# A change to a kernel

A Trainium2 kernel in raw Bass. Each change is traced through the code before it is run; then its result is given, and at the end why.

## The inputs

The reference program's inputs, by name, type and shape:

~~~text
x: float32 [8, 512, 256]
ctx_1024: float32 [8, 512, 256]
g_xattn: float32 [2]
g_ffn: float32 [2]
L0_xattn_Wq: float32 [256, 256]
L0_xattn_bq: float32 [256]
L0_xattn_Wk: float32 [256, 256]
L0_xattn_bk: float32 [256]
L0_xattn_Wv: float32 [256, 256]
L0_xattn_bv: float32 [256]
L0_xattn_Wo: float32 [256, 256]
L0_xattn_bo: float32 [256]
L0_ffn_w_gate: float32 [704, 256]
L0_ffn_w_up: float32 [704, 256]
L0_ffn_w_down: float32 [256, 704]
L1_xattn_Wq: float32 [256, 256]
L1_xattn_bq: float32 [256]
L1_xattn_Wk: float32 [256, 256]
L1_xattn_bk: float32 [256]
L1_xattn_Wv: float32 [256, 256]
L1_xattn_bv: float32 [256]
L1_xattn_ln_gamma: float32 [256]
L1_xattn_ln_beta: float32 [256]
L1_ffn_weight: float32 [256, 256]
L1_ffn_bias: float32 [256]
~~~

## The kernel

This version passes the check below. Parts that the changes do not touch are left out, as marked.

~~~python
import numpy as np
from contextlib import ExitStack
import concourse.bass as bass
from concourse import mybir
F32 = mybir.dt.float32
F16 = mybir.dt.float16
BF16 = mybir.dt.bfloat16
U32 = mybir.dt.uint32
ALU = mybir.AluOpType
ACT = mybir.ActivationFunctionType
AX_X = mybir.AxisListType.X
P = 128
B, T, D = 8, 512, 256
H, DK = 16, 16
F = 704
KEEP = int(T * 0.9)
DROP = T - KEEP
TT = T // P
# ... lines 19 to 22 left out
NEG = -1.0e30
# ... lines 24 to 32 left out
        self.sem, self.n = sem, 0
    def up(self):
        self.n += 1
        return self.sem, 1
    def now(self):
        return self.sem, self.n
class Mem:
    def __init__(self, nc, ctx, whole):
        self.nc, self.ctx, self.whole = nc, ctx, whole
    def sb(self, name, shape, dt=F32):
        return self.ctx.enter_context(self.nc.sbuf_tensor(name, shape, dt))
    def two(self, name, shape, dt=F32):
        return [self.sb(f"{name}{n}", shape, dt) for n in range(2)]
    def ps(self, name, shape, dt=F32):
        return self.ctx.enter_context(self.nc.psum_tensor(name, shape, dt))
    def sem(self, name):
        return self.whole.enter_context(self.nc.semaphore("s_" + name))
class Weights:
    def __init__(self, m):
        self.ident = m.sb("ident", [P, P])
        self.ident16 = m.sb("ident16", [P, P], F16)
        self.wo = m.sb("wo", [P, DC, D])
        self.rows = m.sb("rows", [P, 7, D])
# ... lines 56 to 85 left out
def build(nc, a, out):
    with ExitStack() as ctx:
        scr = Scratch(nc)
# ... lines 89 to 95 left out
def prepare(nc, whole, a, w, ey):
    with ExitStack() as ctx:
# ... lines 98 to 106 left out
        bank = [m.ps(f"pp{n}", [P, 512]) for n in range(4)]
        s_w, s_vec = m.sem("w_load"), m.sem("vec_load")
        s_set, s_const = m.sem("const_set"), m.sem("const")
# ... lines 110 to 115 left out
        def _(e):
# ... lines 117 to 120 left out
            for n, name in enumerate(["L0_xattn_bq", "L0_xattn_bk"]):
                e.dma_start(brow[:, n], a[name].unsqueeze(0)).then_inc(s_vec, 16)
# ... lines 123 to 125 left out
            for n, name in enumerate(["L0_xattn_bv", "L1_xattn_bv", "L0_xattn_bo", "L1_xattn_ln_gamma",
                                      "L1_xattn_ln_beta"]):
                e.dma_start(w.rows[:, n], a[name].partition_broadcast(P)).then_inc(s_vec, 16)
            e.dma_start(w.rows[:, B8], a["L1_ffn_bias"].partition_broadcast(P)).then_inc(s_vec, 16)
# ... lines 130 to 135 left out
        def _(e):
            e.memset(w.ident[:, :], 0.0).then_inc(s_set, 1)
            e.memset(w.ident16[:, :], 0.0).then_inc(s_set, 1)
            e.memset(ones[:, :], 1.0).then_inc(s_set, 1)
            e.memset(ey.blk[:, :], 0.25).then_inc(s_set, 1)
            e.wait_ge(s_set, 4)
# ... lines 142 to 145 left out
            e.affine_select(out=bv, in_=bv, compare_op=ALU.is_ge, fill=0.0, base=0,
                            pattern=[[-DK, P // DK], [0, DK]], channel_multiplier=1).then_inc(s_const, 1)
            e.wait_ge(s_const, 3)
            e.affine_select(out=bv, in_=bv, compare_op=ALU.is_ge, fill=0.0, base=DK - 1,
                            pattern=[[DK, P // DK], [0, DK]], channel_multiplier=-1).then_inc(s_const, 1)
# ... lines 151 to 181 left out
        def _(e):
            for n in range(6):
# ... lines 184 to 189 left out
                dst = w.wo[:, :, :] if n == WO else ey.wt[:, n]
# ... lines 191 to 199 left out
        def _(e):
# ... lines 201 to 210 left out
            for c in range(DC):
                e.tensor_scalar(w8q[:, c], w8n[:, c], m8[:, c, 2:3], ROUND, ALU.mult, ALU.add).then_inc(*dv.up())
                e.tensor_scalar(diag[:, c], w.ident[:, :], m8[:, c, 1:2], None, ALU.mult).then_inc(*dv.up())
            e.wait_ge(*dv.now())
            e.tensor_scalar(w8q[:, :, :], w8q[:, :, :], ROUND, 127.0, ALU.subtract, ALU.min).then_inc(*dv.up())
# ... lines 216 to 231 left out
            e.tensor_scalar(w.rows[:, WS8], bank[3][:, 0:D], w.gate[:, 3:4], None, ALU.mult)
            e.wait_ge(s_cols, 1)
            e.tensor_scalar(ey.cols[:, 0], bank[0][:, 0:DC], 0.25, None, ALU.mult)
            e.tensor_copy(ey.cols[:, 1], bank[0][:, DC:2 * DC])
class Fp4Weights:
    def __init__(self, m, a, w, bank):
        self.a, self.w, self.bank = a, w, bank
        self.gn, self.dn = m.sb("gn", [P, 2 * FC, D]), m.sb("dn", [P, DC, F])
        self.q, self.mag = m.two("fq", [P, FC * D]), m.two("fm", [P, FC * D])
        self.grid = m.sb("fg", [P, FC * D], BF16)
        n = (2 * FC * D + DC * F) // FB
        self.top, self.inv, self.sc, self.hi, self.lo = (m.sb(f"fs{k}", [P, n]) for k in range(5))
        self.ghl, self.dhl = m.sb("ghl", [P, 2, 2 * FC, D], F16), m.sb("dhl", [P, 2, DC, F], F16)
        self.s_zero, self.s_load = m.sem("fp4_zero"), m.sem("fp4_load")
# ... lines 246 to 250 left out
    def third(self, k):
        c = slice(k * FC, k * FC + FC)
        if k < 2:
            x, parts = self.gn[:, c], (self.ghl[:, 0, c], self.ghl[:, 1, c])
        else:
            x, parts = self.dn[:, :, :], (self.dhl[:, 0], self.dhl[:, 1])
        x = blocks(x)
        return x, [blocks(y) for y in parts], k * FC * D // FB, x.shape[1]
    def temps(self, k, nb):
        return [t[:, 0:nb * FB].rearrange("p (n d) -> p n d", d=FB) for t in (self.q[k % 2], self.mag[k % 2], self.grid)]
    def load(self, e):
        a = self.a
        e.wait_ge(self.s_zero, 2)
# ... lines 264 to 268 left out
    def scales(self, e):
        dv = self.dve
        e.wait_ge(self.s_load, 16 * 5)
        n = 0
        for x in (self.gn[:, :, :], self.dn[:, :, :]):
            x = blocks(x)
            s = slice(n, n + x.shape[1])
            n += x.shape[1]
            e.tensor_reduce(self.top[:, s], x, AX_X, ALU.max, apply_absolute_value=True).then_inc(*dv.up())
        s = slice(0, n)
        e.wait_ge(*dv.now())
        e.tensor_scalar(self.sc[:, s], self.top[:, s], 1.0 / 6.0, 1e-12, ALU.mult, ALU.max).then_inc(*dv.up())
        e.tensor_scalar(self.top[:, s], self.top[:, s], W_LIFT / 6.0, 1e-12 * W_LIFT, ALU.mult, ALU.max).then_inc(*dv.up())
        e.wait_ge(*dv.now())
        e.reciprocal(self.inv[:, s], self.sc[:, s]).then_inc(*dv.up())
        e.tensor_scalar(self.hi[:, s].bitcast(U32), self.top[:, s].bitcast(U32), 0xFFFFC000, None,
                        ALU.bitwise_and).then_inc(*dv.up())
        e.wait_ge(*dv.now())
        e.tensor_tensor(self.lo[:, s], self.top[:, s], self.hi[:, s], ALU.subtract).then_inc(self.s_scales, 1)
    def round(self, e, k):
        dv = self.dve
# ... lines 290 to 301 left out
    def split(self, e):
        po = self.pool
        for n in (FC - 1, 2 * FC - 1):
            e.memset(self.gn[:, n], 0.0).then_inc(self.s_zero, 1)
        for k in range(3):
# ... lines 307 to 311 left out
            e.tensor_tensor(grid, q, mag, ALU.subtract).then_inc(*po.up())
# ... lines 313 to 319 left out
    def transposes(self, e):
        ident16, bank = self.w.ident16, self.bank
        e.wait_ge(self.s_split, 3)
        n = 0
        for part in range(2):
            for ic in range(DC):
                for g in range(2):
                    self.free(e, n)
                    for c in range(FC):
                        k = P if c < FC - 1 else FL
                        ins = e.transpose(bank[n % 4][:, c * P:c * P + k],
                                          self.ghl[0:k, part, g * FC + c, ic * P:ic * P + P], ident16[0:k, 0:k])
                    ins.then_inc(self.s_turned, 1)
                    n += 1
        for part in range(2):
            for h in range(2):
                self.free(e, n)
                for c in range(3 * h, 3 * h + 3):
                    k = P if c < FC - 1 else FL
                    for oc in range(DC):
                        o = (c - 3 * h) * D + oc * P
                        ins = e.transpose(bank[n % 4][0:k, o:o + P], self.dhl[:, part, oc, c * P:c * P + k],
                                          ident16[:, :])
                ins.then_inc(self.s_turned, 1)
                n += 1
    def copies(self, e, odd):
        bank, wgu, wdn = self.bank, self.w.wgu, self.w.wdn
        done = self.s_odd if odd else self.s_even
        def copy(dst, src):
            return e.tensor_copy(dst, src) if odd else e.activation(dst, src, ACT.Copy)
        n = 0
        for part in range(2):
            for ic in range(DC):
                for g in range(2):
                    if n % 2 == odd:
                        e.wait_ge(self.s_turned, n + 1)
                        copy(wgu[:, ic, part, g * F:g * F + F], bank[n % 4][:, 0:F]).then_inc(done, 1)
                    n += 1
        for part in range(2):
            for h in range(2):
                if n % 2 == odd:
                    e.wait_ge(self.s_turned, n + 1)
                    full = 3 if h == 0 else 2
                    ins = copy(wdn[:, 3 * h:3 * h + full, part],
                               bank[n % 4][:, 0:full * D].rearrange("p (c n) -> p c n", c=full))
                    if h == 1:
                        ins = copy(wdn[0:FL, FC - 1, part], bank[n % 4][0:FL, 2 * D:3 * D])
                    ins.then_inc(done, 1)
                n += 1
def project(nc, whole, a, w, ey, scr):
    wt, cols, rows, ident = ey.wt, ey.cols, w.rows, w.ident
    with ExitStack() as ctx:
        m = Mem(nc, ctx, whole)
        st, mv = m.two("st", [P, TT, 6]), m.two("mv", [P, TT, 2])
        ve, rs, tmp = m.two("ve", [P, TT]), m.two("rs", [P, TT]), m.two("tmp", [P, TT])
        tl = m.two("tl", [P, TT])
        xn = m.two("xn", [P, TT, D])
        xT, cT = m.two("xT", [P, DC, T]), m.two("cT", [P, DC, T])
        q_p, k_p = m.two("q_p", [P, 2, DC, T], F16), m.two("k_p", [P, 2, DC, T], F16)
        v_s, m_s = m.two("v_s", [P, TT, D]), m.two("m_s", [P, DC * D + D])
        gram, x1, rb = m.two("gram", [P, DC, D]), m.two("x1", [P, DC, D]), m.two("rb", [P, D])
        c1, c1w = m.two("c1", [P, DC]), m.two("c1w", [P, DC, P])
        kvt, kvs = m.two("kvt", [P, DC, P]), m.two("kvs", [P, DC, P])
        ones = m.sb("ones_c", [P, P])
        psT = m.ps("psT", [P, 2, 512])
        psE = m.ps("psE", [P, 2, 512])
        psP = m.ps("psP", [P, 4, 512])
        fp4 = Fp4Weights(m, a, w, [x[:, n].bitcast(F16) for x in (psT, psE) for n in range(2)])
# ... lines 388 to 399 left out
        def _(e):
            def store(b):
                p = b % 2
                e.wait_ge(s_dve_q, b + 1)
                for n in range(3):
                    e.dma_start(scr.q[b].rearrange("c w d h t -> w (d h) c t")[n], q_p[p][:, n // 2]).then_inc(s_out[p], 16)
                e.wait_ge(s_dve_k, b + 1)
                for n in range(3):
                    e.dma_start(scr.k[b].rearrange("c w d h t -> w (d h) c t")[n], k_p[p][:, n % 2]).then_inc(s_out[p], 16)
                e.wait_ge(s_dve_v, b + 1)
                e.dma_start(scr.v[b], v_s[p][:, :, :]).then_inc(s_out[p], 16)
            def store_m(b):
                e.wait_ge(s_dve_m, b + 1)
                e.wait_ge(s_act_m, b + 1)
                e.dma_start(scr.m[b], m_s[b % 2][:, :]).then_inc(s_out_m[b % 2], 16)
            fp4.load(e)
            for b in range(B):
# ... lines 417 to 420 left out
                store(b)
# ... lines 422 to 431 left out
        def _(e):
            def transposes(src):
                for c in range(DC):
                    for t in range(TT):
                        ins = e.transpose(psT[:, c, t * P:t * P + P], src[:, t, c * P:c * P + P], ident[:, :])
                return ins
            def into(bank, n, src):
                for oc in range(DC):
                    for ic in range(DC):
                        ins = e.matmul(psP[:, bank + oc], wt[:, n, ic, oc * P:oc * P + P], src[:, ic],
# ... lines 442 to 475 left out
            for b in range(B):
# ... lines 477 to 495 left out
                for t in range(TT):
# ... lines 497 to 501 left out
                for ic in range(DC):
                    for t in range(TT):
                        ins = e.matmul(psP[:, 2, ic * D:ic * D + D], ey.c_in[p][:, t, ic * P:ic * P + P],
                                       ey.c_in[p][:, t], start=(t == 0), stop=(t == TT - 1))
# ... lines 506 to 513 left out
        def _(e):
# ... lines 515 to 517 left out
            def norm(b):
                p = b % 2
                e.wait_ge(ey.s_x[p], 16 * (b // 2 + 1))
                for t in range(TT):
                    e.bn_stats(st[p][:, t], ey.x_in[p][:, t]).then_inc(*dv.up())
                e.wait_ge(*dv.now())
                for t in range(TT):
                    e.bn_aggr(mv[p][:, t], st[p][:, t]).then_inc(*dv.up())
# ... lines 526 to 528 left out
                y, v, t = rs[p][:, :], ve[p][:, :], tmp[p][:, :]
# ... lines 530 to 539 left out
                for t in range(TT):
                    ins = e.tensor_scalar(xn[p][:, t], ey.x_in[p][:, t], mv[p][:, t, 0:1], rs[p][:, t:t + 1],
                                          ALU.subtract, ALU.mult)
                ins.then_inc(s_dve_xn, 1)
            def parts(dst, bank, bias):
                for c in range(DC):
                    ins = e.scalar_tensor_tensor(out=dst[:, 1, c], in0=psP[:, bank + c], scalar=bias[:, c:c + 1],
                                                 in1=dst[:, 0, c], op0=ALU.add, op1=ALU.subtract)
                return ins
            def matrix_rb(b):
                p = b % 2
                e.wait_ge(s_pe_x1, b + 1)
                for c in range(DC):
                    e.scalar_tensor_tensor(out=x1[p][:, c], in0=rows[:, BV1], scalar=c1[p][:, c:c + 1],
                                           in1=psE[:, 0, c * D:c * D + D], op0=ALU.mult, op1=ALU.add)
                e.scalar_tensor_tensor(out=rb[p][:, :], in0=rows[:, BV1], scalar=float(T), in1=psE[:, 1, 0:D],
                                       op0=ALU.mult, op1=ALU.add).then_inc(s_dve_rb, 1)
            def matrix_kv(b):
# ... lines 558 to 565 left out
                e.tensor_tensor(kvs[p][:, :, :], kvt[p][:, :, :],
                                ey.blk[:, :].unsqueeze(1).to_broadcast([P, DC, P]), ALU.mult).then_inc(s_dve_kv, 1)
# ... lines 568 to 574 left out
            for b in range(B):
# ... lines 576 to 585 left out
                parts(q_p[p], 0, cols[:, 0]).then_inc(s_dve_q, 1)
# ... lines 587 to 589 left out
                parts(k_p[p], 2, cols[:, 1]).then_inc(s_dve_k, 1)
# ... lines 591 to 593 left out
                e.tensor_tensor(v_s[p][:, :, :], psP[:, 0:2].rearrange("p a (b n) -> p (a b) n", b=2),
                                rows[:, BV].unsqueeze(1).to_broadcast([P, TT, D]), ALU.add).then_inc(s_dve_v, 1)
# ... lines 596 to 604 left out
                    fp4.scales(e)
                if b == 1:
                    fp4.round(e, 0)
            matrix_rb(B - 1)
            matrix_kv(B - 1)
            matrix_m(B - 1)
            fp4.copies(e, 1)
        @block.scalar
        def _(e):
            e.preload_act_table_set("natural_log_exp_and_others")
            def guess(b):
                p = b % 2
                e.wait_ge(s_dve_var, b + 1)
                e.activation(tl[p][:, :], ve[p][:, :], ACT.Ln).then_inc(s_act_ln, 1)
                e.wait_ge(s_act_ln, b + 1)
                e.activation(rs[p][:, :], tl[p][:, :], ACT.Exp, scale=-0.5).then_inc(s_act_rs, 1)
            def matrix(b):
                p = b % 2
                if b >= 2:
                    e.wait_ge(s_out_m[p], 16 * (b // 2))
                e.wait_ge(s_pe_m, b + 1)
                e.activation(m_s[p][:, 0:DC * D], psE[:, 0], ACT.Copy).then_inc(s_act_m, 1)
            guess(0)
            for b in range(B):
                p = b % 2
                if b >= 2:
                    e.wait_ge(s_out[p], 16 * 7 * (b // 2))
                e.wait_ge(s_pe_xT, b + 1)
                e.activation(xT[p][:, :, :], psT[:, :], ACT.Copy).then_inc(s_act_xT, 1)
                e.wait_ge(s_pe_cT, b + 1)
                if b >= 2:
                    e.wait_ge(s_dve_m, b - 1)
                for c in range(DC):
                    ins = e.activation(cT[p][:, c], psT[:, c], ACT.Copy, accum_out=c1[p][:, c:c + 1])
                ins.then_inc(s_act_cT, 1)
                e.wait_ge(s_pe_q, b + 1)
                for c in range(DC):
                    ins = e.activation(q_p[p][:, 0, c], psP[:, c], ACT.Identity, bias=cols[:, 0, c:c + 1])
                ins.then_inc(s_act_q, 1)
                e.wait_ge(s_pe_k, b + 1)
                for c in range(DC):
                    ins = e.activation(k_p[p][:, 0, c], psP[:, 2 + c], ACT.Identity, bias=cols[:, 1, c:c + 1])
                ins.then_inc(s_act_k, 1)
                if b:
                    matrix(b - 1)
                if b + 1 < B:
                    guess(b + 1)
                e.wait_ge(s_pe_gram, b + 1)
                e.activation(gram[p][:, :, :].rearrange("p c n -> p (c n)"), psP[:, 2], ACT.Copy).then_inc(s_act_gram, 1)
            matrix(B - 1)
            fp4.copies(e, 0)
        @block.gpsimd
# ... lines 657 to 706 stand in the diff
            return n if 0 <= n < count else None
        def half(z):
            u, k = z // HALVES, z % HALVES
            return u, k // 2 % TT, k // (2 * TT) * 2 + k % 2
        def starts(z, at):
            return within((z - at) // HALVES, UNITS) if (z - at) % HALVES == 0 else None
# ... lines 713 to 785 stand in the diff
            def column_sums(g):
                u, n = g // GROUPS, g % GROUPS
                e.wait_ge(s_recip, g + 1)
                if n == 0:
                    e.wait_ge(s_rank, u)
                for j in range(4):
                    e.matmul(ps_c[32 * j:32 * j + 32, :], rz[:, n % TT, n // TT, j], ea[g % RING][:, j],
                             start=(n == 0), stop=(n == GROUPS - 1)).then_inc(s_colsum, 1)
            def values(g):
                u, n = g // GROUPS, g % GROUPS
# ... lines 796 to 831 stand in the diff
                        column_sums(g)
                else:
# ... lines 834 to 880 stand in the diff
                    e.tensor_scalar(rank[:, :], ps_c[:, ::-1], -1.0, None, ALU.mult).then_inc(s_rank, 1)
                    e.wait_ge(s_rank, u + 1)
                elif n <= 2 * ROUNDS and n % 2:
                    left = DROP - (n - 1) // 2 * 8
                    e.wait_ge(*dv.now())
                    e.max(top[:, :], rank[:, :]).then_inc(*dv.up())
                    if left < 8:
                        e.wait_ge(*dv.now())
                        e.memset(top[:, left:8], NEG).then_inc(*dv.up())
                elif n <= 2 * ROUNDS:
                    e.wait_ge(*dv.now())
# ... lines 892 to 934 stand in the diff
                        leave(n)
        @block.scalar
        def _(e):
            e.preload_act_table_set("natural_log_exp_and_others")
# ... lines 939 to 948 stand in the diff
                e.wait_ge(s_score2, 2 * z + 2)
                if z % 2 == 0 and g >= RING:
                    e.wait_ge(s_value, 4 * (g - RING + 1))
                e.activation(prob[g % RING][:, 2 * (z % 2):2 * (z % 2) + 2], ps_b[:, :, :], ACT.Exp).then_inc(s_prob, 1)
            for z in range(LAST):
                r = starts(z, HALVES)
                if r is not None:
                    e.wait_ge(s_exp, 2 * HALVES * (r + 1))
                    e.activation(lnt[r % 2][:, :, :], tot[r % 2][:, :, :], ACT.Ln).then_inc(s_lnt, 1)
                if z < ALL_Z:
                    first(2 * z)
                    first(2 * z + 1)
                b = within(z - LAG, ALL_Z)
                if b is not None:
                    second(b)
def feed(nc, whole, a, out, w, scr):
    ident, ident16, rows = w.ident, w.ident16, w.rows
    N = 2
    U = N * P
    UNITS = B * T // U
    GB, HB = N * D // FB, N * F // FB
    HALF_F = F // 2
    with ExitStack() as ctx:
        m = Mem(nc, ctx, whole)
        res = m.sb("res", [P, UNITS, N, D])
        x_in, att = m.two("x3_in", [P, N, D]), m.two("att3", [P, DC, U])
        mat = m.two("mat", [P, DC * D + D])
        xb = m.two("xb", [P, N, D])
        st = [m.two(f"st3{k}", [P, N, 6]) for k in range(4)]
        mv = [m.two(f"mv3{k}", [P, N, 2]) for k in range(4)]
        ve, rs, tm, nb = ([m.two(f"{x}{k}", [P, N]) for k in range(4)] for x in ("ve3", "rs3", "tm3", "nb3"))
        half = m.sb("half", [P, N])
        gcol = m.sb("gcol", [P, 1])
        one_row = m.sb("one_row", [1, P])
        xn, xq, xm = (m.sb(x, [P, N, D]) for x in ("xn3", "xq3", "xm3"))
        xg = m.sb("xg3", [P, N, D], BF16)
        xs = [m.two(f"xs3{k}", [P, GB]) for k in range(5)]
        xh = m.two("xh3", [P, 2, N, D], F16)
        xT = m.two("xT3", [P, 2, DC, U], F16)
        sil, hid = m.two("sil", [P, N, F]), m.sb("hid", [P, N, F])
        hq, hm = m.sb("hq", [P, N, F]), m.sb("hm", [P, N, F])
        hg = m.sb("hg", [P, N, F], BF16)
        hs = [m.two(f"hs{k}", [P, HB]) for k in range(5)]
        hh = m.two("hh", [P, 2, N, F], F16)
        hT = m.two("hT", [P, FC, 2, U], F16)
        dec, decT = m.two("dec", [P, N, D]), m.two("decT", [P, DC, U])
        y, n4, o_a = (m.sb(x, [P, N, D]) for x in ("y3", "n43", "o_a"))
        z, zg, rb, r4, ob, o_b = (m.two(x, [P, N, D]) for x in ("z3", "zg3", "rb3", "r43", "ob3", "o_b"))
        am8, sc8, iv8 = (m.two(x, [P, N]) for x in ("am8", "sc8", "iv8"))
        q8, q8T = m.two("q8", [P, N, D], F16), m.two("q8T", [P, DC, U], F16)
        gu = m.ps("gu", [P, 4, 512])
        tr16 = m.ps("tr16", [P, 1024], F16)
        tr32 = m.ps("tr32", [P, 512])
        w_ps = m.ps("w_ps", [P, 512])
        o_ps = m.ps("o_ps", [P, 512])
        s_ldx, s_ldm, s_sto = ([m.sem(f"{n}{p}") for p in range(2)] for n in ("ldx", "ldm", "sto"))
        s_const, s_col, s_one = m.sem("half"), m.sem("col"), m.sem("one_row")
        s_dve, s_pool = m.sem("feed_dve"), m.sem("feed_pool")
        (s_pool_bias, s_pool_rs0, s_pool_x, s_pool_h, s_pool_rs1, s_pool_rs2, s_pool_zg, s_pool_rs3, s_pool_ob,
         s_pool_out) = (m.sem(f"pool_{n}") for n in ("bias", "rs0", "x", "h", "rs1", "rs2", "zg", "rs3", "ob", "out"))
# ... lines 1009 to 1017 left out
        def unit(n):
            return n if 0 <= n < UNITS else None
        @block.sync
        def _(e):
            def load(u):
# ... lines 1023 to 1026 left out
                for c in range(DC):
                    e.dma_start(att[p][:, c], scr.c[c, j][:, p * U:p * U + U]).then_inc(s_ldx[p], 16)
            load(0)
            for i in range(UNITS + 4):
                if i + 1 < UNITS:
                    load(i + 1)
                u2, u4 = unit(i - 2), unit(i - 4)
                if u2 is not None:
                    if u2 >= 2:
                        e.wait_ge(s_pe_o, u2 - 1)
                    e.dma_start(mat[u2 % 2][:, :], scr.m[u2 // 2]).then_inc(s_ldm[u2 % 2], 16)
# ... lines 1038 to 1041 left out
            for p in range(2):
                e.wait_ge(s_sto[p], 16 * UNITS // 2)
        @block.gpsimd
        def _(e):
            po = Tally(s_pool)
            e.memset(one_row[:, :], 1.0).then_inc(s_one, 1)
            e.memset(half[:, :], -0.5).then_inc(s_const, 1)
            e.wait_ge(s_const, 1)
            def add_bias(u):
# ... lines 1051 to 1054 left out
                e.tensor_tensor(xb[p][:, :, :], x_in[p][:, :, :],
                                rows[:, BO].unsqueeze(1).to_broadcast([P, N, D]), ALU.add).then_inc(s_pool_bias, 1)
            def rsqrt(k, p):
                return e.tensor_tensor(rs[k][p][:, :], ve[k][p][:, :], half[:, :], ALU.pow)
            add_bias(0)
            for i in range(UNITS + 4):
# ... lines 1061 to 1064 left out
                if u3 is not None:
                    p = u3 % 2
                    e.wait_ge(s_dve_x2, u3 + 1)
                    e.tensor_tensor(rb[p][:, :, :], res[:, u3],
                                    rows[:, BET].unsqueeze(1).to_broadcast([P, N, D]), ALU.add).then_inc(*po.up())
                    e.wait_ge(s_dve_var2, u3 + 1)
                    rsqrt(2, p).then_inc(s_pool_rs2, 1)
                if i + 1 < UNITS:
                    add_bias(i + 1)
                if u0 is not None:
# ... lines 1075 to 1078 left out
                    e.tensor_tensor(blocks(xg[:, :, :]), blocks(xq[:, :, :]), blocks(xm[:, :, :]),
                                    ALU.subtract).then_inc(*po.up())
# ... lines 1081 to 1084 left out
                if u3 is not None:
                    p = u3 % 2
                    e.wait_ge(s_act_z, u3 + 1)
                    e.tensor_tensor(zg[p][:, :, :], z[p][:, :, :],
                                    rows[:, GAM].unsqueeze(1).to_broadcast([P, N, D]), ALU.mult).then_inc(s_pool_zg, 1)
                if u1 is not None:
# ... lines 1091 to 1094 left out
                    e.tensor_tensor(blocks(hg[:, :, :]), blocks(hq[:, :, :]), blocks(hm[:, :, :]),
                                    ALU.subtract).then_inc(*po.up())
# ... lines 1097 to 1108 left out
                if u3 is not None:
                    p = u3 % 2
                    e.tensor_tensor(ob[p][:, :, :], r4[p][:, :, :],
                                    rows[:, B8].unsqueeze(1).to_broadcast([P, N, D]), ALU.add).then_inc(s_pool_ob, 1)
# ... lines 1113 to 1120 left out
        def _(e):
            e.wait_ge(s_one, 1)
            def products(dst, pairs):
                for n, (left, right) in enumerate(pairs):
                    ins = e.matmul(dst, left, right, start=(n == 0), stop=(n == len(pairs) - 1))
# ... lines 1126 to 1132 left out
            def wo_product(u):
                p = u % 2
                e.wait_ge(s_ldx[p], 48 * (u // 2 + 1))
                for t in range(N):
                    ins = products(w_ps[:, t * D:t * D + D],
                                   [(att[p][:, c, t * P:t * P + P], w.wo[:, c]) for c in range(DC)])
                ins.then_inc(s_pe_wo, 1)
            def hidden_T(u, r):
                p = u % 2
                for n in range(2):
                    c = 2 * r + n
                    k_n = P if c < FC - 1 else FL
                    for k in range(2):
                        for t in range(N):
                            o = (n * 2 + k) * U + t * P
                            ins = e.transpose(tr16[0:k_n, o:o + P], hh[p][:, k, t, c * P:c * P + k_n], ident16[:, :])
                ins.then_inc(s_pe_hT, 1)
            wo_product(0)
            for i in range(UNITS + 4):
                u0, u1, u2, u3, u4 = (unit(i - d) for d in range(5))
                if u3 is not None:
# ... lines 1154 to 1158 left out
                    for c in range(DC):
                        for t in range(N):
                            ins = e.transpose(tr32[:, c * U + t * P:c * U + t * P + P],
                                              dec[p][:, t, c * P:c * P + P], ident[:, :])
# ... lines 1163 to 1188 left out
                if u4 is not None:
# ... lines 1190 to 1196 left out
                    for c in range(DC):
                        for t in range(N):
                            ins = e.transpose(tr16[:, c * U + t * P:c * U + t * P + P],
                                              q8[p][:, t, c * P:c * P + P], ident16[:, :])
# ... lines 1201 to 1226 left out
                if u0 is not None:
# ... lines 1228 to 1235 left out
                    for k in range(2):
                        for c in range(DC):
                            for t in range(N):
                                o = (k * DC + c) * U + t * P
                                ins = e.transpose(tr16[:, o:o + P], xh[p][:, k, t, c * P:c * P + P], ident16[:, :])
# ... lines 1241 to 1246 left out
                    if i + 1 < UNITS:
# ... lines 1248 to 1257 left out
        def _(e):
            def normal(dst, x, k, p):
                for t in range(N):
                    ins = e.activation(dst[:, t], x[:, t], ACT.Identity, scale=rs[k][p][:, t:t + 1],
                                       bias=nb[k][p][:, t:t + 1])
# ... lines 1263 to 1266 left out
            for i in range(UNITS + 4):
# ... lines 1268 to 1321 left out
                if u3 is not None:
# ... lines 1323 to 1326 left out
                    e.activation(q8[p][:, :, :], n4[:, :, :], ACT.Copy, bias=-ROUND).then_inc(s_act_q8, 1)
        @block.vector
        def _(e):
# ... lines 1330 to 1332 left out
            def stats(x, k, p):
                for t in range(N):
                    e.bn_stats(st[k][p][:, t], x[:, t]).then_inc(*dv.up())
                e.wait_ge(*dv.now())
                for t in range(N):
                    e.bn_aggr(mv[k][p][:, t], st[k][p][:, t]).then_inc(*dv.up())
                e.wait_ge(*dv.now())
                return e.tensor_scalar(ve[k][p][:, :], mv[k][p][:, :, 1], LN_EPS, None, ALU.add)
            def refine(k, p):
                y, v, t = rs[k][p][:, :], ve[k][p][:, :], tm[k][p][:, :]
# ... lines 1343 to 1350 left out
            def shift_of(k, p):
                return e.scalar_tensor_tensor(out=nb[k][p][:, :], in0=mv[k][p][:, :, 0], scalar=-1.0,
                                              in1=rs[k][p][:, :], op0=ALU.mult, op1=ALU.mult)
            def normal(dst, x, k, p):
                for t in range(N):
                    e.tensor_scalar(dst[:, t], x[:, t], mv[k][p][:, t, 0:1], rs[k][p][:, t:t + 1],
                                    ALU.subtract, ALU.mult).then_inc(*dv.up())
                e.wait_ge(*dv.now())
            def block_max(top, x):
                e.tensor_reduce(top, x, AX_X, ALU.max, apply_absolute_value=True).then_inc(*dv.up())
            def round_blocks(x, q, mag, small, n, done):
                top, inv, sc, hi, lo = small
                e.wait_ge(*dv.now())
                e.tensor_scalar(sc, top, 1.0 / 6.0, 1e-12, ALU.mult, ALU.max).then_inc(*dv.up())
                e.tensor_scalar(top, top, A_LIFT / 6.0, 1e-12 * A_LIFT, ALU.mult, ALU.max).then_inc(*dv.up())
                e.wait_ge(*dv.now())
                e.reciprocal(inv, sc).then_inc(*dv.up())
                e.tensor_scalar(hi.bitcast(U32), top.bitcast(U32), 0xFFFFC000, None, ALU.bitwise_and).then_inc(*dv.up())
                e.wait_ge(*dv.now())
                e.tensor_tensor(lo, top, hi, ALU.subtract).then_inc(*dv.up())
# ... lines 1371 to 1495 left out
~~~

## The check

Each version is built for the chip and then run in the instruction-level simulator with its race detector on. The run must end, and the outputs must be finite and agree with the reference within bounds. A version can fail by a data race, a semaphore race, a deadlock, NaN or inf, wrong values, a read of memory that it has not written, or a refusal by the build. The simulator fills memory that was never written with NaN and refuses most reads of bytes that still belong to an earlier tile. The race detector takes semaphore waits and drains, with what follows from them, as order. Queue order serves between TensorE's matmuls and transposes, except in the row-tile case below; on another engine it does not order a compute instruction's write after an earlier compute instruction's read, whatever the distance. It also counts as data races, when nothing orders them, two engines on one PSUM bank and 32-partition quadrant, reads included; two matmuls from different row tiles of one tiling mode into one bank and quadrant; and two Pool instructions in which different Q7 cores both read or both write the same 16 partitions, the cores being counted from each operand's start partition. A wait on an engine's compute instruction covers its earlier compute instructions. Most reads of SBUF or PSUM bytes last written under another tensor's name are refused, padding included.

## Change 1, to the kernel above

~~~diff
--- before.py
+++ after.py
@@ -657,50 +657,47 @@
         def _(e):
             fp4.split(e)
 def attend(nc, whole, w, scr):
-    ident, ident16 = w.ident, w.ident16
     HU = H // 2
     NP = HU // 2
     UNITS = 2 * B
     GROUPS = 2 * TT
     HALVES = 2 * GROUPS
     ALL_G, ALL_Z = UNITS * GROUPS, UNITS * HALVES
-    LAG = 26
+    LAG = 39
     RING = 4
+    BUFS = 4
     ROUNDS = -(-DROP // 8)
-    ABANKS = 3
-    KA, KB = 3 * DK, 3 * DK + 3
-    PLACED = 6 * 16
+    KA, KB = 3 * DK, 3 * DK + 4
+    NSHIFT = 3
+    DROPPED = 60000.0
+    PLACED = 2 * 4 * 16
     LAST = ALL_Z + LAG + 6
     with ExitStack() as ctx:
         m = Mem(nc, ctx, whole)
-        q_st, k_st = ([m.sb(f"{x}{n}", [P, NP, T], F16) for n in range(3)] for x in ("q_st", "k_st"))
+        q_st, k_st = ([m.sb(f"{x}{n}", [P, NP, T], F16) for n in range(BUFS)] for x in ("q_st", "k_st"))
         v_in = m.two("v_in", [P, TT, P])
         ea = [m.sb(f"ea{n}", [P, 4, T]) for n in range(RING)]
         prob = [m.sb(f"prob{n}", [P, 4, T]) for n in range(RING)]
-        vw = m.two("vw", [P, TT, HU, 32])
         rz = m.sb("rz", [P, TT, 2, 4, 32])
         nmax, tot, lnt = (m.two(n, [P, TT, HU]) for n in ("nmax", "tot", "lnt"))
         neg, rem = m.sb("neg", [P, TT, HU]), m.sb("rem", [P, TT, HU])
-        part = m.two("part", [P, TT, 3, HU], F16)
-        row = m.two("row", [3 * HU, T], F16)
-        rank, top, kept = m.sb("rank", [P, T]), m.sb("top", [P, 8]), m.sb("kept", [P, T])
+        part = m.sb("part", [P, TT, 32], F16)
+        row = m.two("row", [P, TT, 32], F16)
+        rank, top = m.sb("rank", [P, T]), m.sb("top", [P, 8])
+        drop = m.two("drop", [P, T], F16)
         att = m.two("att", [P, T])
-        ps_a = m.ps("ps_a", [P, ABANKS, 512])
+        ps_a = m.ps("ps_a", [P, 4, 512])
         ps_b = m.ps("ps_b", [P, 2, 512])
         ps_v = m.ps("ps_v", [P, 512])
         ps_c = m.ps("ps_c", [P, 512])
-        ps_k = m.ps("ps_k", [P, 512])
-        ps_r = ps_k[:, T // 2:].bitcast(F16)
-        s_zero = m.sem("at_zero")
-        s_kset = [m.sem(f"k_set{n}") for n in range(3)]
-        s_lx, s_ly = ([m.sem(f"at_{n}{p}") for p in range(3)] for n in ("lx", "ly"))
-        s_lr = [m.sem(f"at_lr{p}") for p in range(3)]
+        s_zero, s_vset = m.sem("at_zero"), m.sem("v_set")
+        s_set = [m.sem(f"st_set{n}") for n in range(BUFS)]
+        s_ls, s_lr, s_ld = ([m.sem(f"at_{n}{p}") for p in range(BUFS)] for n in ("ls", "lr", "ld"))
         s_lv, s_lo = ([m.sem(f"at_{n}{p}") for p in range(2)] for n in ("lv", "lo"))
-        s_score, s_max, s_exp, s_score2 = m.sem("score"), m.sem("max"), m.sem("exp"), m.sem("score2")
-        s_prob = m.sem("prob")
+        s_score, s_exp, s_score2 = m.sem("score"), m.sem("exp"), m.sem("score2")
+        s_max, s_prob = m.sem("max"), m.sem("prob")
         s_recip, s_colsum, s_value = m.sem("recip"), m.sem("colsum"), m.sem("value")
-        s_lnt, s_part, s_partT, s_row = m.sem("lnt"), m.sem("part"), m.sem("partT"), m.sem("row")
-        s_rank, s_kept, s_mask, s_vw, s_att = (m.sem(n) for n in ("rank", "kept", "mask", "vw", "att"))
+        s_lnt, s_row, s_rank, s_drop, s_att = (m.sem(n) for n in ("lnt", "row", "rank", "drop", "att"))
         s_dve = m.sem("at_dve")
         block = ctx.enter_context(nc.Block())
         def within(n, count):
@@ -713,73 +710,81 @@
         @block.sync
         def _(e):
             def load(u):
-                b = u % 3
-                if u < 3:
-                    e.wait_ge(s_kset[b], 1)
+                b = u % BUFS
+                if u < BUFS:
+                    e.wait_ge(s_set[b], 2)
                 else:
-                    e.wait_ge(s_score2, (u - 2) * 2 * HALVES)
-                for n, s_l in ((0, s_lx), (1, s_ly)):
-                    c = slice(n * NP // 2, (n + 1) * NP // 2)
-                    for h in range(2):
-                        for st, s in ((q_st, scr.q), (k_st, scr.k)):
-                            src = s[u // 2, u % 2].rearrange("w d (r h) t -> h (w d) r t", h=2)[h]
-                            e.dma_start(st[b][64 * h:64 * h + KA, c], src[:, c]).then_inc(s_l[b], 16)
+                    e.wait_ge(s_score2, (u - BUFS + 1) * 2 * HALVES)
+                for h in range(2):
+                    for st, s in ((q_st, scr.q), (k_st, scr.k)):
+                        src = s[u // 2, u % 2].rearrange("w d (r h) t -> h (w d) r t", h=2)[h]
+                        e.dma_start(st[b][64 * h:64 * h + KA], src).then_inc(s_ls[b], 16)
             def load_values(u):
                 if u >= 2:
-                    e.wait_ge(s_vw, u - 1)
+                    e.wait_ge(s_value, 4 * GROUPS * (u - 1))
                 e.dma_start(v_in[u % 2][:, :, :],
                             scr.v[u // 2][:, :, u % 2 * P:u % 2 * P + P]).then_inc(s_lv[u % 2], 16)
-            def place_rows(u):
+            def place_shifts(u):
                 e.wait_ge(s_row, u + 1)
                 for h in range(2):
-                    for n in range(3):
-                        o = 64 * h + KA + n
-                        e.dma_start(q_st[u % 3][o:o + 1].rearrange("a r t -> a (r t)"),
-                                    row[u % 2][(2 * n + h) * NP:(2 * n + h + 1) * NP]).then_inc(s_lr[u % 3], 16)
+                    o = 64 * h + KA
+                    for j in range(4):
+                        src = row[u % 2][32 * j + 12 * h:32 * j + 12 * h + 12]
+                        dst = q_st[u % BUFS][o:o + NSHIFT].rearrange("n r (t j c) -> n r t j c", t=TT, j=4)
+                        e.dma_start(dst[:, :, :, j], src).then_inc(s_lr[u % BUFS], 16)
+            def place_dropped(u):
+                e.wait_ge(s_drop, u + 1)
+                for h in range(2):
+                    o = 64 * h + KA + NSHIFT
+                    for r in range(NP):
+                        n = 32 * (r % 2 * 2 + h) + r // 2
+                        e.dma_start(k_st[u % BUFS][o:o + 1, r], drop[u % 2][n:n + 1]).then_inc(s_ld[u % BUFS], 16)
             def store(u, r):
                 e.wait_ge(s_att, 2 * u + r + 1)
                 for j in range(4):
                     o = (4 * r + j) * DK
                     e.dma_start(scr.c[u % 2, u // 2, o:o + DK], att[r][32 * j:32 * j + DK]).then_inc(s_lo[r], 16)
-            for i in range(UNITS + 4):
+            for i in range(UNITS + 5):
                 if i < UNITS:
                     load(i)
                 if 0 <= i - 3 < UNITS:
-                    store(i - 3, 1)
-                if i < UNITS:
-                    load_values(i)
+                    store(i - 3, 0)
                 if 0 <= i - 1 < UNITS:
-                    place_rows(i - 1)
+                    place_shifts(i - 1)
                 if 0 <= i - 2 < UNITS:
-                    store(i - 2, 0)
+                    place_dropped(i - 2)
+                if 0 <= i - 4 < UNITS:
+                    store(i - 4, 1)
+                if 0 <= i - 2 < UNITS:
+                    load_values(i - 2)
             for r in range(2):
                 e.wait_ge(s_lo[r], 4 * 16 * UNITS)
         @block.gpsimd
         def _(e):
-            for n in (1, 2):
-                e.memset(k_st[n][:, :, :], 1.0).then_inc(s_kset[n], 1)
             e.memset(rz[:, :, :, :, :], 0.0).then_inc(s_zero, 1)
-            for n in range(2):
-                e.memset(vw[n][:, :, :, :], 0.0).then_inc(s_zero, 1)
+            e.memset(part[:, :, :], 0.0).then_inc(s_zero, 1)
+            for n in range(1, BUFS):
+                e.memset(q_st[n][:, :, :], 1.0).then_inc(s_set[n], 1)
+                e.memset(k_st[n][:, :, :], 1.0).then_inc(s_set[n], 1)
         @block.tensor
         def _(e):
             def score(bank, u, t, r, h, left, right, rows):
-                o = 64 * h
-                return e.matmul(bank, left[u % 3][o:o + rows, r, t * P:t * P + P], right[u % 3][o:o + rows, r],
+                o, b = 64 * h, u % BUFS
+                return e.matmul(bank, left[b][o:o + rows, r, t * P:t * P + P], right[b][o:o + rows, r],
                                 start=True, stop=True)
-            def first(g):
-                u, t, r = half(g // 2)
-                if g % (2 * HALVES) == 0:
-                    e.wait_ge(s_lx[u % 3], 64 * (u // 3 + 1))
-                if g % (2 * HALVES) == HALVES:
-                    e.wait_ge(s_ly[u % 3], 64 * (u // 3 + 1))
-                if g >= ABANKS:
-                    e.wait_ge(s_exp, g - ABANKS + 1)
-                score(ps_a[:, g % ABANKS], u, t, r, g % 2, q_st, k_st, KA).then_inc(s_score, 1)
+            def first(z):
+                u, t, r = half(z)
+                if z % HALVES == 0:
+                    e.wait_ge(s_ls[u % BUFS], 64 * (u // BUFS + 1))
+                if z >= 2:
+                    e.wait_ge(s_exp, 2 * z - 2)
+                for h in range(2):
+                    score(ps_a[:, z % 2 * 2 + h], u, t, r, h, q_st, k_st, KA).then_inc(s_score, 1)
             def second(z):
                 u, t, r = half(z)
                 if z % HALVES == 0:
-                    e.wait_ge(s_lr[u % 3], PLACED * (u // 3 + 1))
+                    e.wait_ge(s_lr[u % BUFS], PLACED * (u // BUFS + 1))
+                    e.wait_ge(s_ld[u % BUFS], PLACED * (u // BUFS + 1))
                 e.wait_ge(s_prob, z)
                 for h in range(2):
                     score(ps_b[:, h], u, t, r, h, k_st, q_st, KB).then_inc(s_score2, 1)
@@ -796,36 +801,18 @@
                 t = n % TT
                 e.wait_ge(s_prob, 2 * g + 2)
                 if n == 0:
-                    e.wait_ge(s_vw, u + 1)
+                    e.wait_ge(s_lv[u % 2], 16 * (u // 2 + 1))
+                if g == 0:
+                    e.wait_ge(s_vset, 1)
                 if t == 0:
                     e.wait_ge(s_att, g // TT)
                 for j in range(4):
-                    e.matmul(ps_v[32 * j:32 * j + 32, :], vw[u % 2][:, t, n // TT * 4 + j], prob[g % RING][:, j],
+                    o = (n // TT * 4 + j) * DK
+                    e.matmul(ps_v[32 * j:32 * j + DK, :], v_in[u % 2][:, t, o:o + DK], prob[g % RING][:, j],
                              start=(t == 0), stop=(t == TT - 1)).then_inc(s_value, 1)
             for z in range(LAST):
                 if z < ALL_Z:
-                    first(2 * z)
-                b = within(z - LAG, ALL_Z)
-                if b is not None:
-                    second(b)
-                if z < ALL_Z:
-                    first(2 * z + 1)
-                r, k = starts(z, HALVES + 2), starts(z, HALVES + 13)
-                if r is not None:
-                    e.wait_ge(s_part, r + 1)
-                    e.wait_ge(s_row, r)
-                    e.wait_ge(s_vw, max(r - 1, 0))
-                    for t in range(TT):
-                        ins = e.transpose(ps_r[0:3 * HU, t * P:t * P + P],
-                                          part[r % 2][:, t].rearrange("p n h -> p (n h)"), ident16[:, :])
-                    ins.then_inc(s_partT, 1)
-                if k is not None:
-                    e.wait_ge(s_kept, k + 1)
-                    e.wait_ge(s_vw, k)
-                    for t in range(TT):
-                        ins = e.matmul(ps_k[:, t * HU:t * HU + HU], kept[:, t * P:t * P + P],
-                                       ident[:, :].rearrange("p (j x) -> p x j", j=4)[:, 0:2], start=True, stop=True)
-                    ins.then_inc(s_mask, 1)
+                    first(z)
                 if z % 2:
                     g = within((z - 5) // 2, ALL_G)
                     if g is not None:
@@ -834,50 +821,56 @@
                     g = within((z - LAG - 4) // 2, ALL_G)
                     if g is not None:
                         values(g)
+                b = within(z - LAG, ALL_Z)
+                if b is not None:
+                    second(b)
         @block.vector
         def _(e):
             dv = Tally(s_dve)
-            e.memset(k_st[0][:, :, :], 1.0).then_inc(s_kset[0], 1)
-            def maximum(g):
-                u, t, r = half(g // 2)
-                n = g % 2 * NP + r
-                e.wait_ge(s_score, g + 1)
-                e.tensor_reduce(nmax[u % 2][:, t, n:n + 1], ps_a[:, g % ABANKS], AX_X, ALU.max,
-                                negate=True).then_inc(s_max, 1)
+            e.memset(q_st[0][:, :, :], 1.0).then_inc(s_set[0], 1)
+            e.memset(k_st[0][:, :, :], 1.0).then_inc(s_set[0], 1)
+            e.memset(ps_v[:, :], 0.0).then_inc(s_vset, 1)
+            def maxima(z):
+                u, t, r = half(z)
+                e.wait_ge(s_score, 2 * z + 2)
+                e.tensor_reduce(nmax[u % 2][:, t].rearrange("p (h r) -> p r h", h=2)[:, r],
+                                ps_a[:, z % 2 * 2:z % 2 * 2 + 2], AX_X, ALU.max, negate=True).then_inc(s_max, 1)
             def reciprocals(g):
                 u, n = g // GROUPS, g % GROUPS
                 t, r = n % TT, n // TT
                 e.wait_ge(s_exp, 4 * (g + 1))
                 if g == 0:
-                    e.wait_ge(s_zero, 3)
+                    e.wait_ge(s_zero, 2)
                 if g >= GROUPS:
                     e.wait_ge(s_colsum, 4 * (g - GROUPS + 1))
                 e.reciprocal(rz[:, t, r, :, r].rearrange("p (a h) -> p a h", h=2),
                              tot[u % 2][:, t].rearrange("p (h r) -> p r h", h=2)[:, 2 * r:2 * r + 2]).then_inc(s_recip, 1)
-            def shift_parts(u):
+            def shifts(u):
                 p = u % 2
+                parts = part[:, :, 0:NSHIFT * HU].rearrange("p t (h n r) -> p t n h r", h=2, n=NSHIFT)
+                both = [x[:, :, :].rearrange("p t (h r) -> p t h r", h=2) for x in (neg, rem)]
                 e.wait_ge(s_lnt, u + 1)
+                e.tensor_tensor(neg[:, :, :], nmax[p][:, :, :], lnt[p][:, :, :], ALU.subtract).then_inc(*dv.up())
+                e.wait_ge(*dv.now())
+                e.tensor_copy(parts[:, :, 0], both[0]).then_inc(*dv.up())
+                e.wait_ge(*dv.now())
+                e.tensor_tensor(both[1], both[0], parts[:, :, 0], ALU.subtract).then_inc(*dv.up())
+                e.wait_ge(*dv.now())
+                e.tensor_copy(parts[:, :, 1], both[1]).then_inc(*dv.up())
+                e.wait_ge(*dv.now())
+                e.tensor_tensor(both[1], both[1], parts[:, :, 1], ALU.subtract).then_inc(*dv.up())
+                e.wait_ge(*dv.now())
+                e.tensor_copy(parts[:, :, 2], both[1]).then_inc(*dv.up())
+                e.wait_ge(*dv.now())
                 if u >= 2:
-                    e.wait_ge(s_partT, u - 1)
-                e.tensor_tensor(neg[:, :, :], nmax[p][:, :, :], lnt[p][:, :, :], ALU.subtract).then_inc(*dv.up())
-                e.wait_ge(*dv.now())
-                e.tensor_copy(part[p][:, :, 0], neg[:, :, :]).then_inc(*dv.up())
-                e.wait_ge(*dv.now())
-                e.tensor_tensor(rem[:, :, :], neg[:, :, :], part[p][:, :, 0], ALU.subtract).then_inc(*dv.up())
-                e.wait_ge(*dv.now())
-                e.tensor_copy(part[p][:, :, 1], rem[:, :, :]).then_inc(*dv.up())
-                e.wait_ge(*dv.now())
-                e.tensor_tensor(rem[:, :, :], rem[:, :, :], part[p][:, :, 1], ALU.subtract).then_inc(*dv.up())
-                e.wait_ge(*dv.now())
-                e.tensor_copy(part[p][:, :, 2], rem[:, :, :]).then_inc(s_part, 1)
-            def shift_row(u):
-                e.wait_ge(s_partT, u + 1)
-                if u >= 2:
-                    e.wait_ge(s_lr[(u - 2) % 3], PLACED * ((u - 2) // 3 + 1))
-                e.tensor_copy(row[u % 2][:, :], ps_r[0:3 * HU, 0:T]).then_inc(s_row, 1)
+                    e.wait_ge(s_lr[(u - 2) % BUFS], PLACED * ((u - 2) // BUFS + 1))
+                e.transpose(row[p][:, :, :].rearrange("p t c -> p (t c)"),
+                            part[:, :, :].rearrange("p t c -> p (t c)")).then_inc(s_row, 1)
             def rank_step(u, n):
                 if n == 0:
                     e.wait_ge(s_colsum, 4 * GROUPS * (u + 1))
+                    if u:
+                        e.wait_ge(s_drop, u)
                     e.tensor_scalar(rank[:, :], ps_c[:, ::-1], -1.0, None, ALU.mult).then_inc(s_rank, 1)
                     e.wait_ge(s_rank, u + 1)
                 elif n <= 2 * ROUNDS and n % 2:
@@ -892,43 +885,28 @@
                     e.match_replace(rank[:, :], top[:, :], rank[:, :], NEG).then_inc(*dv.up())
                 elif n == 2 * ROUNDS + 1:
                     e.wait_ge(*dv.now())
-                    if u:
-                        e.wait_ge(s_mask, u)
-                    e.tensor_scalar(kept[:, :], rank[:, ::-1], NEG / 2, None, ALU.is_gt).then_inc(s_kept, 1)
-            def weigh(u):
-                e.wait_ge(s_mask, u + 1)
-                e.wait_ge(s_lv[u % 2], 16 * (u // 2 + 1))
-                if u >= 2:
-                    e.wait_ge(s_value, 4 * GROUPS * (u - 1))
-                for t in range(TT):
-                    ins = e.tensor_tensor(vw[u % 2][:, t, :, 0:DK],
-                                          v_in[u % 2][:, t].rearrange("p (h d) -> p h d", h=HU),
-                                          ps_k[:, t * HU:t * HU + HU].unsqueeze(2).to_broadcast([P, HU, DK]), ALU.mult)
-                ins.then_inc(s_vw, 1)
+                    if u >= 2:
+                        e.wait_ge(s_ld[(u - 2) % BUFS], PLACED * ((u - 2) // BUFS + 1))
+                    e.tensor_scalar(drop[u % 2][:, :], rank[:, ::-1], NEG / 2, -DROPPED, ALU.is_lt,
+                                    ALU.mult).then_inc(s_drop, 1)
             def leave(n):
                 e.wait_ge(s_value, 4 * TT * (n + 1))
                 if n >= 2:
                     e.wait_ge(s_lo[n % 2], 64 * (n // 2))
                 e.tensor_copy(att[n % 2][:, :], ps_v[:, :]).then_inc(s_att, 1)
             for z in range(LAST):
-                for s in range(2):
-                    if z < ALL_Z:
-                        maximum(2 * z + s)
-                    rs = 2 * (z - HALVES - 4) + s
-                    u, n = rs // (2 * HALVES), rs % (2 * HALVES)
-                    if 0 <= u < UNITS and n < 2 * ROUNDS + 2:
-                        rank_step(u, n)
+                if z < ALL_Z:
+                    maxima(z)
+                u, n = (z - HALVES - 4) // HALVES, (z - HALVES - 4) % HALVES
+                if 0 <= u < UNITS and n < 2 * ROUNDS + 2:
+                    rank_step(u, n)
                 if z % 2:
                     g = within((z - 3) // 2, ALL_G)
                     if g is not None:
                         reciprocals(g)
-                r, y, x = starts(z, HALVES + 1), starts(z, HALVES + 2), starts(z, HALVES + 13)
+                r = starts(z, HALVES + 1)
                 if r is not None:
-                    shift_parts(r)
-                if y is not None:
-                    shift_row(y)
-                if x is not None:
-                    weigh(x)
+                    shifts(r)
                 if (z - LAG - 10) % (2 * TT) == 1:
                     n = within((z - LAG - 10) // (2 * TT), 2 * UNITS)
                     if n is not None:
@@ -939,10 +917,11 @@
             def first(g):
                 u, t, r = half(g // 2)
                 n, c = g % 2 * NP + r, g // 4
-                e.wait_ge(s_max, g + 1)
+                if g % 2 == 0:
+                    e.wait_ge(s_max, g // 2 + 1)
                 if g % 4 == 0 and c >= RING:
                     e.wait_ge(s_colsum, 4 * (c - RING + 1))
-                e.activation(ea[c % RING][:, g % 4], ps_a[:, g % ABANKS], ACT.Exp, bias=nmax[u % 2][:, t, n:n + 1],
+                e.activation(ea[c % RING][:, g % 4], ps_a[:, g % 4], ACT.Exp, bias=nmax[u % 2][:, t, n:n + 1],
                              accum_out=tot[u % 2][:, t, n:n + 1]).then_inc(s_exp, 1)
             def second(z):
                 g = z // 2
~~~

### Trace

1. The hunks in order.
   - Constants: LAG 26→39, BUFS=4, KB=52, NSHIFT=3, PLACED=128.
   - Buffers: `q_st`/`k_st` become four each. `part` is single, `row` is [P,TT,32], `drop` is new, and `vw`, `kept`, `ps_k` and `ps_r` are gone. `ps_a` has 4 banks.
   - Semaphores: `s_set`, `s_ls`, `s_ld`, `s_drop` and `s_vset` are new.
   - Sync: new `load`, `place_shifts`, `place_dropped`, and a new order.
   - Pool: memsets of `rz`, `part`, and buffers 1..3.
   - PE: `first(z)` issues two scores; `values` uses `v_in` directly; the transposes and mask matmuls are removed.
   - DVE: `maxima`, `shifts` with a DVE transpose, `drop`, one rank step per z.
   - ACT: banks `g % 4`, `s_max` per pair.

2. Numbers: T=512, KEEP=460, DROP=52, ROUNDS=7, TT=4, HU=8, NP=4, GROUPS=8, HALVES=16, UNITS=16, ALL_Z=256, LAST=301. PSUM needs 4+2+1+1 = 8 banks, which fits. In SBUF, two more `q_st` and two more `k_st` add 16 KiB; `vw` gives back 8 KiB, with `kept` and `row` returning more. Growth is small.

3. Scores: are the `ps_a` banks free when `first(z)` writes? It uses banks `z % 2 * 2 + h` and waits `s_exp` ≥ 2z-2. At z=2 that is 2: g=0 and 1, exactly the readers of banks 0 and 1. Each exp waits `s_max` g//2+1 at even g, so the reduce is finished too. The two heads sit in row tiles 0 and 64 but in different banks. `second` likewise uses `ps_b[:, h]` and waits `s_prob` z.

4. `maxima(z)` output is `nmax[:, t]` viewed "p r h" at [:, r]: [P,2], step 4. Input [P,2,512] reduces to the same shape, and g%2*NP+r is the address ACT reads. Reuse of `nmax`/`tot` two units later: the maximum waits on scores, which wait on exps; exps wait on `s_max`, which covers earlier DVE reads. The Ln read of `tot` is followed by `s_lnt`, which `shifts` awaits before any later `s_max`. Ordered.

5. Initial contents: `s_set[0]` gets two DVE memsets, `s_set[1..3]` two Pool memsets each, and `load` waits 2. Rows 48-50 of `k_st` and row 51 of `q_st` stay 1.0, because loads write only 48 rows. PE sees them through `s_ls`, whose DMAs follow that wait. No NaN row among the 52.

6. Shifts layout. The column of `part` is h*12+n*4+r. The Trainium skill's VectorE page gives independent 32×32 block transposes, so row[32j+c, t, x] = part[32j+x, t, c]. The token is t*128+32j+x, and the destination `(t j c)` is the same. Source rows 32j+12h..+12 run (n r), destination is n, r, t, c: 1536 elements on each side in one order. The shapes differ, [12,4,32] against [3,4,4,32]; the passing code's [4,512] into [1,2048] shows that equal shapes were not needed. Whether the builder limits this four-level pattern is not printed. The partition stays dim 0 on both sides.

7. `part` is now single: can unit u+1 write it while the transpose of u reads? No wait names `s_row` on DVE, and queue order is not enough. But `shifts(u+1)` first issues `e.tensor_tensor(neg...)` with `dv.up()` and waits `dv.now()`. That instruction is later than transpose u, so the wait covers it. The Pool zeroing of `part` is awaited by `s_zero` 2 in `reciprocals(0)` at z=3, before `shifts(0)` at z=17. Columns 24-31 are zero, not unwritten. The tensor_tensor patterns have three free dims (32,12,1), within three 3-D patterns.

8. `row[p]` reuse waits `s_lr[(u-2)%4]` ≥ 128*((u-2)//4+1). `place_shifts` issues 2×4 DMAs ×16 = 128, matching. Could unit u+4's increments meet the wait? They need `s_row` u+5, after `shifts(u+2)` made the wait, and `load(u+4)` needs unit u's seconds, past PE's wait. No semaphore race. `s_ld`: 2×4 DMAs = 128, with the same argument through `s_drop`.

9. Drop row. Reciprocals put head (h, r) in rz column r//2 of j=2*(r%2)+h, so its column sum lies in partition 32j+r//2. That equals `n = 32 * (r % 2 * 2 + h) + r // 2`. `rank[:, ::-1]` undoes the reversal; `is_lt` NEG/2 times -60000 fits F16. Row 51 adds it per key, since `k_st` is stationary in `second`; exp gives 0, the effect the `kept` mask had on values. A kept key adds -0.

10. Removed waits: `s_mask` guarded `kept`; now `rank` is rewritten at n=0 after `s_drop` ≥ u. `drop[u % 2]` waits `s_ld` of u-2. `s_vw` guarded `v_in`; now `load_values(u)` waits `s_value` ≥ 32*(u-1), all of unit u-2.

11. `values` writes 16 partitions per quadrant while `leave` copies 128. Are rows 16-31 unwritten? `e.memset(ps_v[:, :], 0.0)` on DVE writes them in fp32, and PE waits `s_vset` 1 at g==0. Column tiles start at 0/32/64/96 and differ in quadrant. Offset (n//TT*4+j)*16 is head 2r+h, as before.

12. Rank timing: unit u runs z=16u+20..16u+35, 16 steps in 16 trips. Each step waits `dv.now()` where it depends on the former.

13. Deadlock, middle unit u. `second` begins on PE at 16u+39 and needs `place_dropped(u)`, in sync trip i=u+2. Ahead of it: `load(u+2)` needs seconds of u-2, done at 16u+22; `store(u-1,0)` needs leave(2u-2) at DVE z=50+16u-16 = 16u+34, whose last values are PE z=16u+34; `place_shifts(u+1)` needs DVE 16u+33; `s_drop` comes at 16u+35. All precede 39, and first(16u+39) is issued before the wait. `load_values(u)` follows in the same trip; `values` of u begin at 16u+44.

14. Other cycles: `load(u)` needs seconds of u-4, ended at 16u-10, before PE 16u. Column sums of u begin at 16u+5, after rank n=0 of u-1 at DVE 16u+4. ACT `second` at group g needs values(g-4), PE z=36+2g, before second(2g) at 39+2g. leave(2u+1) at 16u+58 needs `store(u-1,1)` in trip u+3, behind DVE 16u+51. None closes.

15. Ends: second(255) at z=294, values(127) and leave(31) at 298, under 301. Sync runs to i=20; store(15,1) is at 19, so `s_lo` reaches 1024 each.

16. Weighing: no race, hang or wrong index found. The riskiest new access is the single `part`, closed by the `dv.now()` wait after `neg`; next is the four-level `place_shifts` DMA, on which only the builder could object. The forecast is that the version passes.

Verdict before the run: it passes the check (chance of passing: 77 in 100).

### Result

The version passed the check. It also gave the right result on a Trainium2 chip.

## Why change 1 passed

A near version failed with a data race:

~~~text
RaceCondition: Single-core race (core 0)
WRITE(rank) without proper synchronization with prior op READ(rank) which is DVE instruction #382, but this WRITE is only synchronized with DVE instructions through #380.
Prior Instruction I-5369 : DVE TensorScalarPtr wait:S[s_at_dve]>=27 out=[dt.float16@drop0_set:[[512, 128], [1, 512]]] in=[dt.float32@rank_set+511:[[512, 128], [-1, 512]], -500000000000000000000000000000, -60000] op0=AluOpType.is_lt reverse0=False op1=AluOpType.mult reverse1=False apply_transpose=False is_tensor_scalar_addr=False is_scalar_tensor_tensor=False is_tensor_tensor_scan=False negate_second_output=False  update:S[s_drop]++1
[cut]
~~~

From that version to this one:

~~~diff
--- before.py
+++ after.py
@@ -870,4 +870,6 @@
                 if n == 0:
                     e.wait_ge(s_colsum, 4 * GROUPS * (u + 1))
+                    if u:
+                        e.wait_ge(s_drop, u)
                     e.tensor_scalar(rank[:, :], ps_c[:, ::-1], -1.0, None, ALU.mult).then_inc(s_rank, 1)
                     e.wait_ge(s_rank, u + 1)
@@ -906,5 +908,5 @@
                 if r is not None:
                     shifts(r)
-                if (z - LAG - 10) % (2 * TT) == 2:
+                if (z - LAG - 10) % (2 * TT) == 1:
                     n = within((z - LAG - 10) // (2 * TT), 2 * UNITS)
                     if n is not None:
~~~

The easiest place to break was the reuse of `rank`. The removed path ordered it indirectly: `weigh(u)` on DVE waited `s_mask`, which PE raised only after `e.wait_ge(s_kept, k + 1)`. So the read of `rank` that made `kept` was finished before the next unit's step 0.

The replacement is `if u: e.wait_ge(s_drop, u)` ahead of `e.tensor_scalar(rank[:, :], ps_c[:, ::-1], ...)`. The near version lacks it. Its message names the read: the `drop0` instruction, unit 0, at `s_at_dve>=27` (two `shifts` of 6 plus 15 rank increments). The unordered write is likely unit 1's step 0 at z=36, one trip after the read at z=35. The `s_colsum` wait of 64 needs only `reciprocals(15)`, issued at z=33, so it does not cover that read.

The deciding rule comes from the check and the message: DVE queue order does not order a write after an earlier read. The Trainium skill likewise says the VectorE drain does not make a same-engine read-after-write safe, which is a different hazard. The other differing line, the `leave` offset, is not named by the message.

The trace in hindsight. Step 10 decided it: "`rank` is rewritten at n=0 after `s_drop` ≥ u". It did not note that the removed `s_mask` wait in `weigh` had also protected `rank`.

Step 2 is false: "two more `q_st` and two more `k_st` add 16 KiB". The count goes from three to four, so one more of each, 8 KiB per partition. With `drop`, `row` and `part` 11008 bytes are added and 12672 removed, a net fall of 1664.

The other recounted numbers hold. Step 6 left open whether the builder takes the four-level `place_shifts` DMA; the result settles that it does, with right values on the chip too. The lines by which steps 13 and 14 place `values` are all printed, in the listing and the diff.

To carry over. When a change removes a cross-engine round trip, list every buffer whose reuse its waits ordered, including a same-engine write after read on VectorE such as `rank`, and find the line that now orders each.
